# A change to a kernel

A Trainium2 kernel in raw Bass for eight cores. Each change is traced through the code before it is run; then its result is given, and at the end why.

## The inputs

From the reference program:

~~~python
kernel_name = 'mk_seq_postln_d1_jaxref_1024_cd1a77'
~~~

The reference program's inputs, by name, type and shape, before any split over the cores:

~~~text
L0_attn_x: float32 [16, 2048, 1024]
L0_attn_w_qkv: float32 [1024, 3072]
L0_attn_w_out: float32 [2048, 1024]
L0_attn_alpha: float32 [16]
L0_attn_beta: float32 [16]
L0_ffn_w_gate: int32 [3072, 1024]
L0_ffn_w_up: int32 [3072, 1024]
L0_ffn_w_down: int32 [1024, 3072]
~~~

## The kernel

This version passes the check below. Parts that the changes do not touch are left out, as marked.

~~~python
import numpy as np
import ml_dtypes
from contextlib import ExitStack
import concourse.bass as bass
import concourse.mybir as mybir
from concourse.bass_utils import run_bass_kernel_spmd
F32 = mybir.dt.float32
BF16 = mybir.dt.bfloat16
I32 = mybir.dt.int32
AF = mybir.ActivationFunctionType
OP = mybir.AluOpType
NCORE = 8
SEQ = 2
T = 2048
DM = 1024
NH = 16
ST = 512
NST = T // ST
NCH = ST // 128
NJ = DM // 128
NU = 3072 // 128
NCK = NU // 2
NPR = NJ // 2
NSG = SEQ * NST
NR = 6
W_STEPS = 2 * NJ
N_STEPS = NU
NSTEP = NSG * W_STEPS + (NSG - 1) * N_STEPS
S127_2 = float(np.float32(1.0) / (np.float32(127.0) * np.float32(127.0)))
INV_EPS = 1.0e6
CV = {
# ... lines 32 to 38 left out
PE_PRO = ("k0 q0 v0 k1 den0.0 den0.1 q1 v1 k2 den1.0 den1.1 q2 v2 tx0 tx1 k3 "
          "den2.0 den2.1 q3 v3 tx2 tx3 den3.0 den3.1 wp0.5")
PE_CY = ("k0 w0 v0 w1 q0 ty0 ty1 n0.0 den0.0 n0.1 den0.1 ty2 ty3 k1 n1.0 n1.1 v1 q1 "
# ... lines 42 to 44 left out
ACT_PRO = ("cq0 cq1 ek0 cq2 cq3 eq0 cq4 rc0.0 rc0.1 ek1 cq5 cq6 eq1 cq7 "
           "rc1.0 rc1.1 ek2 cq8 cq9 eq2 ex0 ex1 cq10 rc2.0 rc2.1 ek3 cq11 eq3 "
           "ex2 ex3 cwp0 "
           "cwp1 rc3.0 rc3.1 cwp2 cwp3 cwp4 cwp5")
ACT_CY = ("ek0 cwo6 cwo7 sqa0 eq0 sqa1 ey0 ey1 rc0.0 rc0.1 ey2 ey3 ek1 sqb0 eq1 sqb1 "
# ... lines 50 to 52 left out
DVE_PRO = ("kphi0 sk0.0 sk0.1 qphi0 dr0.0 dr0.1 kv0 sv0.0 sv0.1 stc0 nu0.0 "
# ... lines 54 to 58 left out
DVE_CY = ("kphi0 sk0.0 sk0.1 z0.0 z0.1 z0.2 z0.3 kv0 sv0.0 sv0.1 z1.0 z1.1 "
# ... lines 60 to 67 left out
PE_END = ("w0 w1 n0.0 n0.1 n1.0 n1.1 g0 g1 g2 g3 g4 g5 g6 g7 g8 g9 g10 g11 "
          "g12 g13 g14 g15 g16 g17 g18 g19 g20 g21 g22 g23 f0 f1 f2 f3")
ACT_END = ("sqa0 sqa1 s0 s1 sqb0 s2 sqb1 s3 s4 s5 s6 s7 s8 s9 s10 s11 s12 s13 "
           "s14 s15 s16 s17 s18 s19 s20 s21 s22 s23 fsq0 fsq1 fsq2 fsq3")
DVE_END = ("z0.0 z0.1 z0.2 z0.3 z1.0 z1.1 nma0 z1.2 z1.3 nma1 y0 y1 r0.0 r0.1 "
# ... lines 73 to 76 left out
FROM_NEXT = ("k", "v", "q", "den", "ek", "eq", "rc", "kphi", "sk", "kv", "sv",
             "qphi", "dr", "stc", "nu", "of", "cq", "cwp", "wp", "tx",
             "ex")
FROM_LAST = ("n", "r", "nmb", "sqb", "o")
def steps(pro, cyc, end):
    for cy in range(-1, NSG):
        for tok in (pro if cy < 0 else cyc if cy + 1 < NSG else end).split():
            kind = tok.rstrip("0123456789.")
            nums = tok[len(kind):].split(".")
            sg = cy
            if kind in FROM_NEXT:
                sg = cy + 1
            elif kind in FROM_LAST:
                sg = cy - 1
            if 0 <= sg < NSG:
                yield kind, sg, int(nums[0]), int(nums[-1])
def w_step(sg, h2, j):
    return (0 if sg == 0 else W_STEPS + 40 * (sg - 1)) + h2 * NJ + j
def n_step(sg, h2, m):
    return W_STEPS + 40 * sg + (W_STEPS if sg + 1 < NSG else 0) + h2 * NCK + m
def ring_source(n):
    if n < W_STEPS:
        return "w", 0, n // NJ, n % NJ
    sg, r = divmod(n - W_STEPS, 40)
    if sg + 1 < NSG:
        if r < W_STEPS:
            return "w", sg + 1, r // NJ, r % NJ
        r -= W_STEPS
    return "n", sg, r // NCK, r % NCK
def g_last(m):
    return 1 if m % 3 == 2 else 0
def u_last(m):
    return 2 + m % 3
def d_last(i):
    return 2 + i // 2 % 3
def gu_cast(kind, M):
    last = g_last if kind == "g" else u_last
    return M // NCK <= last(M % NCK)
def gu_stored(kind, M):
    last = g_last if kind == "g" else u_last
    return M // NCK == last(M % NCK)
def is_cast(n):
    kind, sg, h2, i = ring_source(n)
    return sg == 0 if kind == "w" else sg <= d_last(h2 * NCK + i)
def is_stored(n):
    kind, sg, h2, i = ring_source(n)
    return sg == (0 if kind == "w" else d_last(h2 * NCK + i))
def ring_loads(n):
    return sum(not is_cast(k) for k in range(n % NR, n + 1, NR))
def gu_loads(kind, M):
    return sum(not gu_cast(kind, k) for k in range(M % 3, M + 1, 3))
def gu_tiles(M):
    for kind in "gu":
        if gu_cast(kind, M):
            yield kind, M, 0
            yield kind, M, 1
def pool_tiles():
    for M in range(3):
        yield from gu_tiles(M)
    for sg in range(NSG):
        for M in range(NCK * sg + 3, min(NCK * sg + 15, NCK * NSG)):
            yield from gu_tiles(M)
        for i in range(N_STEPS):
            if sg <= d_last(i):
                yield "d", sg, i
TILES = list(pool_tiles())
TILE_NO = {t: n for n, t in enumerate(TILES)}
def build_nc():
    nc = bass.Bass("TRN2", target_bir_lowering=False,
                   dynamic_dma_scratch_size=8192)
    x_in = nc.dram_tensor("x", [SEQ, T, DM], F32, kind="ExternalInput").ap()
    wq_in = nc.dram_tensor("wq", [12, 128, 2048], F32,
                           kind="ExternalInput").ap()
    wo_in = nc.dram_tensor("wo", [W_STEPS, 128, 1024], F32,
                           kind="ExternalInput").ap()
    wg_in = nc.dram_tensor("wg", [NCK, 128, 2048], I32,
                           kind="ExternalInput").ap()
    wu_in = nc.dram_tensor("wu", [NCK, 128, 2048], I32,
                           kind="ExternalInput").ap()
    wd_in = nc.dram_tensor("wd", [N_STEPS, 128, 1024], I32,
                           kind="ExternalInput").ap()
    ab_in = nc.dram_tensor("ab", [1, 2 * NH], F32, kind="ExternalInput").ap()
    cv_in = nc.dram_tensor("cv", [128, 8], F32, kind="ExternalInput").ap()
    ident_in = nc.dram_tensor("ident", [128, 128], BF16,
                              kind="ExternalInput").ap()
    bones_in = nc.dram_tensor("bones", [128, 128], BF16,
                              kind="ExternalInput").ap()
    ones1_in = nc.dram_tensor("ones1", [1, 128], F32, kind="ExternalInput").ap()
    out_d = nc.dram_tensor("out", [SEQ, T, DM], F32, kind="ExternalOutput").ap()
    wq_s = nc.dram_tensor("wq_s", [12, 128, 2048], BF16, kind="Internal").ap()
    wg_s = nc.dram_tensor("wg_s", [NCK, 128, 2048], BF16, kind="Internal").ap()
    wu_s = nc.dram_tensor("wu_s", [NCK, 128, 2048], BF16, kind="Internal").ap()
    wo_s = nc.dram_tensor("wo_s", [W_STEPS, 128, 1024], BF16,
                          kind="Internal").ap()
    wd_s = nc.dram_tensor("wd_s", [N_STEPS, 128, 1024], BF16,
# ... lines 172 to 174 left out
    def sb(name, cols, dt, parts=128):
        return e(nc.sbuf_tensor(name, [parts, cols], dt))
# ... lines 177 to 185 left out
    wq_buf = sb("wq_buf", 3 * 2048, BF16)
    wg_buf = sb("wg_buf", 3 * 2048, BF16)
    wu_buf = sb("wu_buf", 3 * 2048, BF16)
    ring = sb("ring", NR * 1024, BF16)
    xT = sb("xT", NJ * ST, BF16)
    work = sb("work", NCH * DM, F32)
# ... lines 192 to 199 left out
    y1T = sb("y1T", NJ * ST, BF16)
    xy = [sb(f"xy{i}", NCH * DM, BF16) for i in range(3)]
    sgb = [sb(f"sgb{i}", ST, BF16) for i in range(4)]
    hbuf = sb("hbuf", NU * ST, BF16)
    junk = sb("junk", DM, BF16)
    pst = sb("pst", 4 * 1024, I32)
    stat = sb("stat", 48, F32)
    for name, (idx, val) in CV.items():
        nc.const_aps.register(F32, val, cv_sb[:, idx:idx + 1])
    A_ps = e(nc.psum_tensor("A_ps", [128, 1024], F32))
    B_ps = e(nc.psum_tensor("B_ps", [128, 1024], F32))
    C_ps = e(nc.psum_tensor("C_ps", [128, 1024], F32))
    D_ps = e(nc.psum_tensor("D_ps", [128, 1024], F32))
    def bank(c):
        return (C_ps, D_ps)[c // 2][:, (c % 2) * 512:(c % 2) * 512 + 512]
    def w_bank(sg, h2, c):
        if sg == NSG - 1 and h2 == 1:
            return f_bank(c // 2, c % 2)
        return bank(c)
    def n_bank(sg, h2, c):
        return w_bank(sg + 1, h2, c)
    def f_bank(c, h2):
        return (A_ps, B_ps, C_ps, D_ps)[c][:, h2 * 512:h2 * 512 + 512]
    def f_tile(i):
        if i < 8:
            return pst[:, i * 512:i * 512 + 512].bitcast(BF16)
        if i < 16:
            return runs[:, (i - 8) * 512:(i - 8) * 512 + 512].bitcast(BF16)
        if i < 22:
            return wq_buf[:, (i - 16) * 1024:(i - 16) * 1024 + 1024]
        return ebuf[:, (i - 22) * 512:(i - 22) * 512 + 512].bitcast(BF16)
    def t_bank(c):
        return bank(c).bitcast(BF16).rearrange("p (j t) -> p j t", j=NJ)
    def t_cols(dst, c):
        return dst.ap().rearrange("p (j t) -> p j t", j=NJ)[
            :, :, c * 128:(c + 1) * 128]
    def sem(name):
        return e(nc.semaphore(name))
    s_const = sem("s_const")
    s_x0 = [sem(f"s_x0{i}") for i in range(NCH)]
    s_ast = [sem(f"s_ast{i}") for i in range(3)]
    s_pst = [sem(f"s_pst{i}") for i in range(4)]
# ... lines 242 to 244 left out
    s_wq = [sem(f"s_wq{i}") for i in range(3)]
    s_wg = [sem(f"s_wg{i}") for i in range(3)]
    s_wu = [sem(f"s_wu{i}") for i in range(3)]
    s_ring = [sem(f"s_ring{i}") for i in range(NR)]
    s_out = sem("s_out")
    s_wdl = sem("s_wdl")
    s_fin = sem("s_fin")
    st_wq = [sem(f"st_wq{i}") for i in range(12)]
    st_wo = [sem(f"st_wo{i}") for i in range(8)]
    st_wg = [sem(f"st_wg{i}") for i in range(12)]
    st_wu = [sem(f"st_wu{i}") for i in range(12)]
    st_wd = [sem(f"st_wd{i}") for i in range(N_STEPS)]
    p_bc = sem("p_bc")
    p_tx = sem("p_tx")
    p_ty = sem("p_ty")
    p_k = sem("p_k")
    p_v = sem("p_v")
    p_q = sem("p_q")
    p_den = sem("p_den")
    p_ring = sem("p_ring")
    p_g = sem("p_g")
    p_u = sem("p_u")
    p_f = sem("p_f")
    g_cast = sem("g_cast")
    a_cast = sem("a_cast")
# ... lines 270 to 281 left out
    v_x0 = sem("v_x0")
    v_ex = sem("v_ex")
# ... lines 284 to 287 left out
    v_q = sem("v_q")
# ... lines 289 to 301 left out
    def cvap(name, parts=128):
        return cv_sb[0:parts, CV[name][0]:CV[name][0] + 1]
    def ast(i):
        return hbuf[:, i % 3 * 4096:i % 3 * 4096 + 4096].bitcast(F32)
    def ring_stored(eng, n):
        kind, sg, h2, i = ring_source(n)
        if is_stored(n) and kind == "w":
            eng.wait_ge(st_wo[(h2 * NJ + i) // 2], 16)
        elif is_stored(n):
            eng.wait_ge(st_wd[h2 * NCK + i], 16)
    def x_t(sg):
        return xT if sg else y1T
    def two(ap):
        return ap.rearrange("p (o t) -> p o t", o=2)
    def q_twice(a, jj):
        return qb[a % 2][:, jj * 512:(jj + 1) * 512].rearrange(
            "p (o t) -> p o t", o=1).broadcast_to([128, 2, 512])
    def ks_runs(jj):
        return runs[:, jj * 2048 + 1024:jj * 2048 + 2048]
    def kv_runs(jj):
        return runs[:, jj * 2048:jj * 2048 + 1024]
    block = e(nc.Block())
    @block.sync
    def _(s):
        for dst, src in ((cv_sb, cv_in), (bones_sb, bones_in),
                         (ident_sb, ident_in), (ones1_sb, ones1_in), (ab_sb, ab_in)):
            s.dma_start(out=dst[:], in_=src).then_inc(s_const, 16)
        def stage_a(i):
            if i >= 3:
                s.wait_ge(a_cast, i - 2)
            for half in range(2):
                src = (wq_in[i][:, half * 1024:half * 1024 + 1024] if i < 12
                       else wo_in[2 * (i - 12) + half])
                s.dma_start(out=ast(i)[:, half * 1024:half * 1024 + 1024],
                            in_=src).then_inc(s_ast[i % 3], 16)
        def stage_p(n):
            if n >= len(TILES):
                return
            if n >= 4:
                s.wait_ge(g_cast, n - 3)
            kind, M, a = TILES[n]
            if kind == "d":
                src = wd_in[a]
            else:
                src = (wg_in if kind == "g" else wu_in)[M % NCK][
                    :, a * 1024:a * 1024 + 1024]
            s.dma_start(out=pst[:, n % 4 * 1024:n % 4 * 1024 + 1024],
                        in_=src).then_inc(s_pst[n % 4], 16)
        def fill_a(i):
            s.wait_ge(a_cast, i + 1)
            if i < 12:
                t = i % 3
                s.dma_start(out=wq_s[i],
                            in_=wq_buf[:, t * 2048:(t + 1) * 2048]).then_inc(
                                st_wq[i], 16)
            else:
                n = 2 * (i - 12)
                s.dma_start(
                    out=wo_s[n:n + 2].rearrange("s p f -> p s f"),
                    in_=ring[:, n % NR * 1024:(n % NR + 2) * 1024].rearrange(
                        "p (s f) -> p s f", s=2)).then_inc(st_wo[n // 2], 16)
            if i + 3 < 20:
                stage_a(i + 3)
        def fill_p(n):
            s.wait_ge(g_cast, n + 1)
            stage_p(n + 4)
        def x_transpose(sg):
            s.wait_ge(s_xbf[sg], 64)
            s.wait_ge(p_q, 4 * sg)
            for c in range(NCH):
                s.dma_start(
                    out=t_cols(xT, c),
                    in_=xy[sg % 3][:, c * DM:(c + 1) * DM].rearrange(
                        "p (j f) -> p j f", j=NJ),
                    transpose=True).then_inc(s_xt, 16)
        def y1_transpose(sg):
            for c in range(NCH):
                s.wait_ge(v_y1, sg * 4 + c + 1)
                s.wait_ge(p_u, NU * sg)
                s.dma_start(
                    out=t_cols(y1T, c),
                    in_=xy[sg % 3][:, c * DM:(c + 1) * DM].rearrange(
                        "p (j f) -> p j f", j=NJ),
                    transpose=True).then_inc(s_yt, 16)
        def load_wq(idx, t):
            i = 3 * (idx % NPR) + t
            s.wait_ge(st_wq[i], 16)
            s.wait_ge((p_k, p_q, p_v)[t], idx)
            s.dma_start(out=wq_buf[:, t * 2048:(t + 1) * 2048],
                        in_=wq_s[i]).then_inc(s_wq[t], 16)
        def load_gu(M):
            sg, m = divmod(M, NCK)
            slot = M % 3
            for kind, buf, src, st, used, done in (
                    ("g", wg_buf, wg_s, st_wg, p_g, s_wg),
                    ("u", wu_buf, wu_s, st_wu, p_u, s_wu)):
                here = buf[:, slot * 2048:(slot + 1) * 2048]
                if gu_cast(kind, M):
                    for a in range(2):
                        fill_p(TILE_NO[kind, M, a])
                    if gu_stored(kind, M):
                        s.dma_start(out=src[m], in_=here).then_inc(st[m], 16)
                else:
                    s.wait_ge(st[m], 16)
                    if gu_stored(kind, M - 3):
                        s.wait_ge(st[(M - 3) % NCK], 16)
                    s.wait_ge(used, 2 * (M - 2))
                    s.dma_start(out=here, in_=src[m]).then_inc(done[slot], 16)
        def load_ring(n):
            kind, sg, h2, i = ring_source(n)
            here = ring[:, n % NR * 1024:(n % NR + 1) * 1024]
            if kind == "w":
                i += h2 * NJ
                if sg == 0:
                    if i % 2 == 1:
                        fill_a(12 + n // 2)
                    return
                s.wait_ge(st_wo[i // 2], 16)
            else:
                i += h2 * NCK
                if sg <= d_last(i):
                    fill_p(TILE_NO["d", sg, i])
                    if sg == d_last(i):
                        s.dma_start(out=wd_s[i], in_=here).then_inc(
                            st_wd[i], 16)
                    return
                s.wait_ge(st_wd[i], 16)
            s.wait_ge(p_ring, n - NR + 1)
            ring_stored(s, n - NR)
            s.dma_start(out=here, in_=(wo_s if kind == "w" else wd_s)[i]
                        ).then_inc(s_ring[n % NR], 16)
        def load_f(i):
            if i == 0:
                s.wait_ge(g_cast, len(TILES))
            elif i == 8:
                s.wait_ge(v_of, 2 * NPR * NSG)
            elif i == 16:
                for used in (p_k, p_q, p_v):
                    s.wait_ge(used, NPR * NSG)
            elif i == 22:
                s.wait_ge(v_q, NPR * NSG)
            s.wait_ge(st_wd[i], 16)
            s.dma_start(out=f_tile(i), in_=wd_s[i]).then_inc(s_wdl, 16)
        def store_last(c):
            r0 = (NST - 1) * ST + c * 128
            s.wait_ge(v_o, 4 * (NSG - 1) + c + 1)
            s.dma_start(out=out_d[SEQ - 1, r0:r0 + 128, :],
                        in_=work[:, c * DM:(c + 1) * DM]).then_inc(s_fin, 16)
        stage_a(0)
        for c in range(NCH):
            s.dma_start(out=work[:, c * DM:(c + 1) * DM],
                        in_=x_in[0, c * 128:c * 128 + 128, :]).then_inc(
                            s_x0[c], 16)
        stage_a(1)
        stage_a(2)
        for i in range(9):
            fill_a(i)
        for i in range(9, 13):
            fill_a(i)
        load_wq(NPR, 0)
        fill_a(13)
        load_wq(NPR, 1)
        load_wq(NPR, 2)
        for n in range(4):
            stage_p(n)
        for i in range(14, 18):
            fill_a(i)
        load_gu(0)
        load_gu(1)
        for kind, sg, a, b in steps("", PE_CY, PE_END):
# ... lines 472 to 489 left out
            elif kind == "g" and a % 2 == 1:
                M = sg * NCK + a // 2 + 3
# ... lines 492 to 500 left out
    def _(g):
        def cast_x(sg):
            sq, st = divmod(sg, NST)
            if sg >= 3:
                g.wait_ge(v_r2, 8 * (sg - 2))
            for c in range(NCH):
                r0 = st * ST + c * 128
                g.dma_start(out=xy[sg % 3][:, c * DM:(c + 1) * DM],
                            in_=x_in[sq, r0:r0 + 128, :]).then_inc(
                                s_xbf[sg], 16)
        def cast(n, dst):
            g.wait_ge(s_pst[n % 4], 16 * (n // 4 + 1))
            g.tensor_copy(dst, pst[:, n % 4 * 1024:n % 4 * 1024 + 1024]
                          ).then_inc(g_cast, 1)
        def cast_gu(M):
            for kind, _, a in gu_tiles(M):
                used, st, buf = ((p_g, st_wg, wg_buf) if kind == "g"
                                 else (p_u, st_wu, wu_buf))
                if M >= 3:
                    g.wait_ge(used, 2 * (M - 2))
                    if gu_stored(kind, M - 3):
                        g.wait_ge(st[(M - 3) % NCK], 16)
                o = M % 3 * 2048 + a * 1024
                cast(TILE_NO[kind, M, a], buf[:, o:o + 1024])
        def cast_d(sg, i):
            n = n_step(sg, 0, 0) + i
            g.wait_ge(p_ring, n - NR + 1)
            ring_stored(g, n - NR)
            cast(TILE_NO["d", sg, i],
                 ring[:, n % NR * 1024:(n % NR + 1) * 1024])
        def store_out(sg):
            sq, st = divmod(sg, NST)
            for c in range(NCH):
                r0 = st * ST + c * 128
                g.wait_ge(v_o, 4 * sg + c + 1)
                g.dma_start(out=out_d[sq, r0:r0 + 128, :],
                            in_=work[:, c * DM:(c + 1) * DM]).then_inc(
                                s_out, 16)
        g.wait_ge(v_q, 2)
        cast_x(1)
        for M in range(3):
            cast_gu(M)
        for sg in range(NSG):
            for M in range(NCK * sg + 3, min(NCK * sg + 15, NCK * NSG)):
                cast_gu(M)
                if sg == 0 and M == 5:
                    cast_x(2)
                if sg and M == NCK * sg + 4:
                    store_out(sg - 1)
                    if sg + 2 < NSG:
                        cast_x(sg + 2)
            for i in range(N_STEPS):
                if sg <= d_last(i):
                    cast_d(sg, i)
        g.wait_ge(s_out, 64 * (NSG - 1))
    @block.tensor
    def _(t):
# ... lines 558 to 561 left out
        def qkv_group(sg, slot, ps):
            for sub in range(2):
                woff = slot * 2048 + sub * 1024
                for ki in range(NJ):
                    m = t.matmul(
                        ps[:, sub * 512:sub * 512 + 512],
                        wq_buf[:, woff + ki * 128:woff + (ki + 1) * 128],
                        x_t(sg)[:, ki * ST:(ki + 1) * ST],
                        start=(ki == 0), stop=(ki == NJ - 1))
            return m
        def transposes(src, c, done):
            for j in range(NJ):
                m = t.transpose(t_bank(c)[:, j, :],
                                src[:, c * DM + j * 128:c * DM + j * 128 + 128],
                                ident_sb[:])
            m.then_inc(done, 1)
        def wq_ready(idx, slot):
            if idx < NPR:
                t.wait_ge(a_cast, 3 * idx + slot + 1)
            else:
                t.wait_ge(s_wq[slot], 16 * (idx - 3))
        def ring_ready(n):
            if n < W_STEPS:
                t.wait_ge(a_cast, 12 + n // 2 + 1)
            elif is_cast(n):
                _, sg, h2, i = ring_source(n)
                t.wait_ge(g_cast, TILE_NO["d", sg, h2 * NCK + i] + 1)
            else:
                t.wait_ge(s_ring[n % NR], 16 * ring_loads(n))
        def unit(wbuf, U, ps):
            woff = (U // 2 % 3) * 2048 + U % 2 * 1024
            for ki in range(NJ):
                m = t.matmul(
                    ps[:, U % 2 * 512:U % 2 * 512 + 512],
                    wbuf[:, woff + ki * 128:woff + (ki + 1) * 128],
                    y1T[:, ki * ST:(ki + 1) * ST],
                    start=(ki == 0), stop=(ki == NJ - 1))
            return m
        for c in range(NCH):
            t.wait_ge(v_x0, c + 1)
            transposes(xy[0], c, p_tx)
        n_kv = n_den = 0
        for kind, sg, a, b in steps(PE_PRO, PE_CY, PE_END):
            idx = sg * NPR + a
            if kind == "k":
# ... lines 607 to 616 left out
                wq_ready(idx, 0)
                qkv_group(sg, 0, A_ps).then_inc(p_k, 1)
            elif kind == "v":
                if idx:
# ... lines 621 to 623 left out
                wq_ready(idx, 2)
                qkv_group(sg, 2, B_ps).then_inc(p_v, 1)
                n_kv += 1
            elif kind == "q":
                t.wait_ge(a_k, idx + 1)
                wq_ready(idx, 1)
                qkv_group(sg, 1, A_ps).then_inc(p_q, 1)
            elif kind == "den":
                t.wait_ge(v_dr, 2 * idx + b + 1)
# ... lines 633 to 650 left out
            elif kind in ("w", "wp"):
# ... lines 652 to 656 left out
                for j in js:
                    n = w_step(sg, h2, j)
                    ring_ready(n)
# ... lines 660 to 685 left out
            elif kind == "n":
                for k in range(6 * b, 6 * b + 6):
                    n = n_step(sg, a, k)
                    ring_ready(n)
# ... lines 690 to 708 left out
            elif kind == "g":
                U = sg * NU + a
                M = U // 2
# ... lines 712 to 720 left out
                if gu_cast("g", M):
                    t.wait_ge(g_cast, TILE_NO["g", M, 1] + 1)
                else:
                    t.wait_ge(s_wg[M % 3], 16 * gu_loads("g", M))
                unit(wg_buf, U, C_ps).then_inc(p_g, 1)
                if a >= 2:
                    t.wait_ge(v_h, U - 1)
                elif sg:
                    t.wait_ge(v_r2, r_done + 2)
                if gu_cast("u", M):
                    t.wait_ge(g_cast, TILE_NO["u", M, 1] + 1)
                else:
                    t.wait_ge(s_wu[M % 3], 16 * gu_loads("u", M))
                unit(wu_buf, U, D_ps).then_inc(p_u, 1)
            elif kind == "f":
                if a == 0:
# ... lines 737 to 753 left out
    def _(s):
# ... lines 755 to 760 left out
        def cast(i, dst):
            s.wait_ge(s_ast[i % 3], 32 * (i // 3 + 1))
            s.activation(dst, ast(i), AF.Copy).then_inc(a_cast, 1)
        n_sq = n_lnv = 0
        for kind, sg, a, b in steps(ACT_PRO, ACT_CY, ACT_END):
            idx = sg * NPR + a
            n = 2 * idx + b
            if kind == "cq":
                pr, t = divmod(a, 3)
                if pr:
                    s.wait_ge((p_k, p_q, p_v)[t], pr)
                    s.wait_ge(st_wq[a - 3], 16)
                cast(a, wq_buf[:, t * 2048:(t + 1) * 2048])
            elif kind == "cwp" or (kind == "cwo" and sg == 0):
                n0 = 2 * a
                if n0 >= NR:
                    s.wait_ge(p_ring, n0 + 2 - NR)
                    s.wait_ge(st_wo[a - 3], 16)
                cast(12 + a, ring[:, n0 % NR * 1024:(n0 % NR + 2) * 1024])
            elif kind == "ex":
                s.wait_ge(p_tx, NCH + a + 1)
                s.activation(t_cols(xT, a), t_bank(a), AF.Copy).then_inc(
                    a_ex, 1)
# ... lines 784 to 854 left out
            elif kind == "s":
                U = sg * NU + a
# ... lines 857 to 863 left out
    def _(v):
# ... lines 865 to 869 left out
        for c in range(NCH + 1):
            if c < NCH:
                v.wait_ge(s_x0[c], 16)
                v.tensor_copy(xy[0][:, c * DM:(c + 1) * DM],
                              work[:, c * DM:(c + 1) * DM]).then_inc(v_x0, 1)
            if c:
                v.wait_ge(p_tx, c)
                v.tensor_copy(t_cols(y1T, c - 1), t_bank(c - 1)).then_inc(
                    v_ex, 1)
# ... lines 879 to 887 left out
        def scans(sg, a, jj, src, dst, kd):
            j = 2 * a + jj
            for dec in range(2):
                sidx = j * 4 + kd * 2 + dec
                v.tensor_tensor_scan(
                    dst[:, dec * 512:(dec + 1) * 512],
                    dcols_sb[:, dec * 8 + j:dec * 8 + j + 1]
                    .broadcast_to([128, 512]),
                    src[:, jj * 512:(jj + 1) * 512],
                    0.0 if sg % NST == 0 else states_sb[:, sidx:sidx + 1],
                    OP.mult, OP.add).then_inc(v_scan, 1)
        n_add = 0
        for kind, sg, a, b in steps(DVE_PRO, DVE_CY, DVE_END):
# ... lines 901 to 953 left out
            elif kind == "z":
                if b == 0:
                    v.wait_ge(p_ring, w_step(sg, a, NJ - 1) + 1)
                    if sg == 0:
                        v.wait_ge(v_x0, NCH)
# ... lines 959 to 988 left out
            elif kind == "h":
                U = sg * NU + a
# ... lines 991 to 1049 left out
    def tile_kmaj(w, t):
        return (w[:, t * 128:(t + 1) * 128].reshape(NJ, 128, 128)
                .transpose(1, 0, 2).reshape(128, NJ * 128))
    wq = np.empty((12, 128, 2048), dtype=np.float32)
    for pr in range(NPR):
# ... lines 1055 to 1059 left out
    for h2 in range(2):
# ... lines 1061 to 1075 left out
    for h2 in range(2):
# ... lines 1077 to 1094 left out
    for name, (idx, val) in CV.items():
# ... lines 1096 to 1110 left out
def kernel(L0_attn_x, L0_attn_w_qkv, L0_attn_w_out, L0_attn_alpha,
           L0_attn_beta, L0_ffn_w_gate, L0_ffn_w_up, L0_ffn_w_down):
    in_maps = make_inputs(L0_attn_x, L0_attn_w_qkv, L0_attn_w_out,
                          L0_attn_alpha, L0_attn_beta, L0_ffn_w_gate,
                          L0_ffn_w_up, L0_ffn_w_down)
    nc = build_nc()
    res = run_bass_kernel_spmd(nc, in_maps, core_ids=list(range(NCORE)))
    out = np.concatenate(
        [np.asarray(r["out"], dtype=np.float32) for r in res.results], axis=0)
    return out.reshape(16, T, DM)
~~~

## The check

Each version is built for the chip and then run in the instruction-level simulator with its race detector on. The run must end, and the outputs must be finite and agree with the reference within bounds. A version can fail by a data race, a semaphore race, a deadlock, NaN or inf, wrong values, a read of memory that it has not written, or a refusal by the build. The simulator fills memory that was never written with NaN and refuses most reads of bytes that still belong to an earlier tile.

## Change 1, to the kernel above

~~~diff
--- before.py
+++ after.py
@@ -42,11 +42,9 @@
          "g0 g1 den1.0 g2 den1.1 g3 k2 g4 g5 v2 g6 g7 q2 g8 g9 g10 den2.0 "
          "k3 g11 den2.1 g12 v3 g13 g14 q3 g15 g16 g17 den3.0 g18 den3.1 "
          "g19 g20 g21 g22 g23")
-ACT_PRO = ("cq0 cq1 ek0 cq2 cq3 eq0 cq4 rc0.0 rc0.1 ek1 cq5 cq6 eq1 cq7 "
-           "rc1.0 rc1.1 ek2 cq8 cq9 eq2 ex0 ex1 cq10 rc2.0 rc2.1 ek3 cq11 eq3 "
-           "ex2 ex3 cwp0 "
-           "cwp1 rc3.0 rc3.1 cwp2 cwp3 cwp4 cwp5")
-ACT_CY = ("ek0 cwo6 cwo7 sqa0 eq0 sqa1 ey0 ey1 rc0.0 rc0.1 ey2 ey3 ek1 sqb0 eq1 sqb1 "
+ACT_PRO = ("ek0 eq0 rc0.0 rc0.1 ek1 eq1 rc1.0 rc1.1 ek2 eq2 ex0 ex1 "
+           "rc2.0 rc2.1 ek3 eq3 ex2 ex3 rc3.0 rc3.1")
+ACT_CY = ("ek0 sqa0 eq0 sqa1 ey0 ey1 rc0.0 rc0.1 ey2 ey3 ek1 sqb0 eq1 sqb1 "
           "s0 s1 rc1.0 s2 rc1.1 s3 ek2 s4 s5 s6 s7 eq2 s8 s9 s10 rc2.0 ek3 "
           "s11 rc2.1 s12 s13 s14 eq3 s15 s16 s17 rc3.0 s18 rc3.1 "
           "s19 s20 s21 s22 s23")
@@ -75,7 +73,7 @@
            "h23 fr0.0 fr0.1 fnm0 fr1.0 fr1.1 fnm1 fo0 fr2.0 fr2.1 fnm2 fo1 "
            "fr3.0 fr3.1 fnm3 fo2 fo3")
 FROM_NEXT = ("k", "v", "q", "den", "ek", "eq", "rc", "kphi", "sk", "kv", "sv",
-             "qphi", "dr", "stc", "nu", "of", "cq", "cwp", "wp", "tx",
+             "qphi", "dr", "stc", "nu", "of", "wp", "tx",
              "ex")
 FROM_LAST = ("n", "r", "nmb", "sqb", "o")
 def steps(pro, cyc, end):
@@ -122,25 +120,18 @@
     kind, sg, h2, i = ring_source(n)
     return sg == (0 if kind == "w" else d_last(h2 * NCK + i))
 def ring_loads(n):
-    return sum(not is_cast(k) for k in range(n % NR, n + 1, NR))
+    return 16 * sum(is_cast(k) == is_cast(n) for k in range(n % NR, n + 1, NR))
 def gu_loads(kind, M):
-    return sum(not gu_cast(kind, k) for k in range(M % 3, M + 1, 3))
-def gu_tiles(M):
-    for kind in "gu":
-        if gu_cast(kind, M):
-            yield kind, M, 0
-            yield kind, M, 1
-def pool_tiles():
-    for M in range(3):
-        yield from gu_tiles(M)
-    for sg in range(NSG):
-        for M in range(NCK * sg + 3, min(NCK * sg + 15, NCK * NSG)):
-            yield from gu_tiles(M)
-        for i in range(N_STEPS):
-            if sg <= d_last(i):
-                yield "d", sg, i
-TILES = list(pool_tiles())
-TILE_NO = {t: n for n, t in enumerate(TILES)}
+    return 16 * sum(gu_cast(kind, k) == gu_cast(kind, M)
+                    for k in range(M % 3, M + 1, 3))
+def gu_stores(kind, M):
+    return 16 * sum(gu_stored(kind, k) for k in range(M % 3, M + 1, 3))
+def store_head(n):
+    return n - n % 2 if ring_source(n)[0] == "w" else n
+def ring_stores(n):
+    n = store_head(n)
+    return 16 * sum(is_stored(k) and store_head(k) == k
+                    for k in range(n % NR, n + 1, NR))
 def build_nc():
     nc = bass.Bass("TRN2", target_bir_lowering=False,
                    dynamic_dma_scratch_size=8192)
@@ -202,7 +193,7 @@
     sgb = [sb(f"sgb{i}", ST, BF16) for i in range(4)]
     hbuf = sb("hbuf", NU * ST, BF16)
     junk = sb("junk", DM, BF16)
-    pst = sb("pst", 4 * 1024, I32)
+    fbuf = sb("fbuf", 8 * 1024, BF16)
     stat = sb("stat", 48, F32)
     for name, (idx, val) in CV.items():
         nc.const_aps.register(F32, val, cv_sb[:, idx:idx + 1])
@@ -222,7 +213,7 @@
         return (A_ps, B_ps, C_ps, D_ps)[c][:, h2 * 512:h2 * 512 + 512]
     def f_tile(i):
         if i < 8:
-            return pst[:, i * 512:i * 512 + 512].bitcast(BF16)
+            return fbuf[:, i * 1024:i * 1024 + 1024]
         if i < 16:
             return runs[:, (i - 8) * 512:(i - 8) * 512 + 512].bitcast(BF16)
         if i < 22:
@@ -237,8 +228,6 @@
         return e(nc.semaphore(name))
     s_const = sem("s_const")
     s_x0 = [sem(f"s_x0{i}") for i in range(NCH)]
-    s_ast = [sem(f"s_ast{i}") for i in range(3)]
-    s_pst = [sem(f"s_pst{i}") for i in range(4)]
     s_xbf = [sem(f"s_xbf{i}") for i in range(NSG)]
     s_xt = sem("s_xt")
     s_yt = sem("s_yt")
@@ -246,14 +235,17 @@
     s_wg = [sem(f"s_wg{i}") for i in range(3)]
     s_wu = [sem(f"s_wu{i}") for i in range(3)]
     s_ring = [sem(f"s_ring{i}") for i in range(NR)]
+    c_wq = [sem(f"c_wq{i}") for i in range(3)]
+    c_wg = [sem(f"c_wg{i}") for i in range(3)]
+    c_wu = [sem(f"c_wu{i}") for i in range(3)]
+    c_ring = [sem(f"c_ring{i}") for i in range(NR)]
     s_out = sem("s_out")
     s_wdl = sem("s_wdl")
     s_fin = sem("s_fin")
-    st_wq = [sem(f"st_wq{i}") for i in range(12)]
-    st_wo = [sem(f"st_wo{i}") for i in range(8)]
-    st_wg = [sem(f"st_wg{i}") for i in range(12)]
-    st_wu = [sem(f"st_wu{i}") for i in range(12)]
-    st_wd = [sem(f"st_wd{i}") for i in range(N_STEPS)]
+    st_wq = [sem(f"st_wq{i}") for i in range(3)]
+    st_wg = [sem(f"st_wg{i}") for i in range(3)]
+    st_wu = [sem(f"st_wu{i}") for i in range(3)]
+    st_ring = [sem(f"st_ring{i}") for i in range(NR)]
     p_bc = sem("p_bc")
     p_tx = sem("p_tx")
     p_ty = sem("p_ty")
@@ -265,8 +257,6 @@
     p_g = sem("p_g")
     p_u = sem("p_u")
     p_f = sem("p_f")
-    g_cast = sem("g_cast")
-    a_cast = sem("a_cast")
     a_ex = sem("a_ex")
     a_ey = sem("a_ey")
     a_dec = sem("a_dec")
@@ -279,7 +269,6 @@
     a_lnv = sem("a_lnv")
     a_rsta = sem("a_rsta")
     a_rstb = sem("a_rstb")
-    v_x0 = sem("v_x0")
     v_ex = sem("v_ex")
     v_dec = sem("v_dec")
     v_dc = sem("v_dc")
@@ -301,14 +290,32 @@
     v_o = sem("v_o")
     def cvap(name, parts=128):
         return cv_sb[0:parts, CV[name][0]:CV[name][0] + 1]
-    def ast(i):
-        return hbuf[:, i % 3 * 4096:i % 3 * 4096 + 4096].bitcast(F32)
+    def ring_landed(eng, n):
+        eng.wait_ge((c_ring if is_cast(n) else s_ring)[n % NR], ring_loads(n))
+    def gu_landed(eng, kind, M):
+        if kind == "g":
+            done = c_wg if gu_cast(kind, M) else s_wg
+        else:
+            done = c_wu if gu_cast(kind, M) else s_wu
+        eng.wait_ge(done[M % 3], gu_loads(kind, M))
+    def wq_landed(eng, idx, t):
+        if idx < NPR:
+            eng.wait_ge(c_wq[t], 16 * (idx + 1))
+        else:
+            eng.wait_ge(s_wq[t], 16 * (idx - 3))
+    def wq_stored(eng, i):
+        eng.wait_ge(st_wq[i % 3], 16 * (i // 3 + 1))
+    def gu_kept(eng, kind, m):
+        M = (g_last(m) if kind == "g" else u_last(m)) * NCK + m
+        eng.wait_ge((st_wg if kind == "g" else st_wu)[m % 3],
+                    gu_stores(kind, M))
     def ring_stored(eng, n):
-        kind, sg, h2, i = ring_source(n)
-        if is_stored(n) and kind == "w":
-            eng.wait_ge(st_wo[(h2 * NJ + i) // 2], 16)
-        elif is_stored(n):
-            eng.wait_ge(st_wd[h2 * NCK + i], 16)
+        if is_stored(n):
+            eng.wait_ge(st_ring[store_head(n) % NR], ring_stores(n))
+    def wo_kept(eng, i):
+        ring_stored(eng, w_step(0, i // NJ, i % NJ))
+    def wd_kept(eng, i):
+        ring_stored(eng, n_step(d_last(i), i // NCK, i % NCK))
     def x_t(sg):
         return xT if sg else y1T
     def two(ap):
@@ -326,45 +333,18 @@
         for dst, src in ((cv_sb, cv_in), (bones_sb, bones_in),
                          (ident_sb, ident_in), (ones1_sb, ones1_in), (ab_sb, ab_in)):
             s.dma_start(out=dst[:], in_=src).then_inc(s_const, 16)
-        def stage_a(i):
-            if i >= 3:
-                s.wait_ge(a_cast, i - 2)
-            for half in range(2):
-                src = (wq_in[i][:, half * 1024:half * 1024 + 1024] if i < 12
-                       else wo_in[2 * (i - 12) + half])
-                s.dma_start(out=ast(i)[:, half * 1024:half * 1024 + 1024],
-                            in_=src).then_inc(s_ast[i % 3], 16)
-        def stage_p(n):
-            if n >= len(TILES):
-                return
-            if n >= 4:
-                s.wait_ge(g_cast, n - 3)
-            kind, M, a = TILES[n]
-            if kind == "d":
-                src = wd_in[a]
-            else:
-                src = (wg_in if kind == "g" else wu_in)[M % NCK][
-                    :, a * 1024:a * 1024 + 1024]
-            s.dma_start(out=pst[:, n % 4 * 1024:n % 4 * 1024 + 1024],
-                        in_=src).then_inc(s_pst[n % 4], 16)
-        def fill_a(i):
-            s.wait_ge(a_cast, i + 1)
-            if i < 12:
-                t = i % 3
-                s.dma_start(out=wq_s[i],
-                            in_=wq_buf[:, t * 2048:(t + 1) * 2048]).then_inc(
-                                st_wq[i], 16)
-            else:
-                n = 2 * (i - 12)
-                s.dma_start(
-                    out=wo_s[n:n + 2].rearrange("s p f -> p s f"),
-                    in_=ring[:, n % NR * 1024:(n % NR + 2) * 1024].rearrange(
-                        "p (s f) -> p s f", s=2)).then_inc(st_wo[n // 2], 16)
-            if i + 3 < 20:
-                stage_a(i + 3)
-        def fill_p(n):
-            s.wait_ge(g_cast, n + 1)
-            stage_p(n + 4)
+        def store_wq(i):
+            wq_landed(s, i // 3, i % 3)
+            s.dma_start(out=wq_s[i],
+                        in_=wq_buf[:, i % 3 * 2048:(i % 3 + 1) * 2048]).then_inc(
+                            st_wq[i % 3], 16)
+        def store_wo(n):
+            for k in (n, n + 1):
+                ring_landed(s, k)
+            s.dma_start(
+                out=wo_s[n:n + 2].rearrange("s p f -> p s f"),
+                in_=ring[:, n % NR * 1024:(n % NR + 2) * 1024].rearrange(
+                    "p (s f) -> p s f", s=2)).then_inc(st_ring[n % NR], 16)
         def x_transpose(sg):
             s.wait_ge(s_xbf[sg], 64)
             s.wait_ge(p_q, 4 * sg)
@@ -385,7 +365,9 @@
                     transpose=True).then_inc(s_yt, 16)
         def load_wq(idx, t):
             i = 3 * (idx % NPR) + t
-            s.wait_ge(st_wq[i], 16)
+            wq_stored(s, i)
+            if idx == NPR:
+                wq_stored(s, 9 + t)
             s.wait_ge((p_k, p_q, p_v)[t], idx)
             s.dma_start(out=wq_buf[:, t * 2048:(t + 1) * 2048],
                         in_=wq_s[i]).then_inc(s_wq[t], 16)
@@ -397,14 +379,13 @@
                     ("u", wu_buf, wu_s, st_wu, p_u, s_wu)):
                 here = buf[:, slot * 2048:(slot + 1) * 2048]
                 if gu_cast(kind, M):
-                    for a in range(2):
-                        fill_p(TILE_NO[kind, M, a])
                     if gu_stored(kind, M):
-                        s.dma_start(out=src[m], in_=here).then_inc(st[m], 16)
+                        gu_landed(s, kind, M)
+                        s.dma_start(out=src[m], in_=here).then_inc(st[slot], 16)
                 else:
-                    s.wait_ge(st[m], 16)
+                    gu_kept(s, kind, m)
                     if gu_stored(kind, M - 3):
-                        s.wait_ge(st[(M - 3) % NCK], 16)
+                        gu_kept(s, kind, (M - 3) % NCK)
                     s.wait_ge(used, 2 * (M - 2))
                     s.dma_start(out=here, in_=src[m]).then_inc(done[slot], 16)
         def load_ring(n):
@@ -414,58 +395,43 @@
                 i += h2 * NJ
                 if sg == 0:
                     if i % 2 == 1:
-                        fill_a(12 + n // 2)
+                        store_wo(n - 1)
                     return
-                s.wait_ge(st_wo[i // 2], 16)
+                wo_kept(s, i)
             else:
                 i += h2 * NCK
                 if sg <= d_last(i):
-                    fill_p(TILE_NO["d", sg, i])
                     if sg == d_last(i):
+                        ring_landed(s, n)
                         s.dma_start(out=wd_s[i], in_=here).then_inc(
-                            st_wd[i], 16)
+                            st_ring[n % NR], 16)
                     return
-                s.wait_ge(st_wd[i], 16)
+                wd_kept(s, i)
             s.wait_ge(p_ring, n - NR + 1)
             ring_stored(s, n - NR)
             s.dma_start(out=here, in_=(wo_s if kind == "w" else wd_s)[i]
                         ).then_inc(s_ring[n % NR], 16)
         def load_f(i):
-            if i == 0:
-                s.wait_ge(g_cast, len(TILES))
-            elif i == 8:
+            if i == 8:
                 s.wait_ge(v_of, 2 * NPR * NSG)
             elif i == 16:
                 for used in (p_k, p_q, p_v):
                     s.wait_ge(used, NPR * NSG)
             elif i == 22:
                 s.wait_ge(v_q, NPR * NSG)
-            s.wait_ge(st_wd[i], 16)
+            wd_kept(s, i)
             s.dma_start(out=f_tile(i), in_=wd_s[i]).then_inc(s_wdl, 16)
         def store_last(c):
             r0 = (NST - 1) * ST + c * 128
             s.wait_ge(v_o, 4 * (NSG - 1) + c + 1)
             s.dma_start(out=out_d[SEQ - 1, r0:r0 + 128, :],
                         in_=work[:, c * DM:(c + 1) * DM]).then_inc(s_fin, 16)
-        stage_a(0)
-        for c in range(NCH):
-            s.dma_start(out=work[:, c * DM:(c + 1) * DM],
-                        in_=x_in[0, c * 128:c * 128 + 128, :]).then_inc(
-                            s_x0[c], 16)
-        stage_a(1)
-        stage_a(2)
-        for i in range(9):
-            fill_a(i)
-        for i in range(9, 13):
-            fill_a(i)
-        load_wq(NPR, 0)
-        fill_a(13)
-        load_wq(NPR, 1)
-        load_wq(NPR, 2)
-        for n in range(4):
-            stage_p(n)
-        for i in range(14, 18):
-            fill_a(i)
+        for i in range(12):
+            store_wq(i)
+        for t in range(3):
+            load_wq(NPR, t)
+        for n in range(0, NR, 2):
+            store_wo(n)
         load_gu(0)
         load_gu(1)
         for kind, sg, a, b in steps("", PE_CY, PE_END):
@@ -508,26 +474,41 @@
                 g.dma_start(out=xy[sg % 3][:, c * DM:(c + 1) * DM],
                             in_=x_in[sq, r0:r0 + 128, :]).then_inc(
                                 s_xbf[sg], 16)
-        def cast(n, dst):
-            g.wait_ge(s_pst[n % 4], 16 * (n // 4 + 1))
-            g.tensor_copy(dst, pst[:, n % 4 * 1024:n % 4 * 1024 + 1024]
-                          ).then_inc(g_cast, 1)
+        def cast_x0():
+            for c in range(NCH):
+                g.dma_start(out=xy[0][:, c * DM:(c + 1) * DM],
+                            in_=x_in[0, c * 128:c * 128 + 128, :]).then_inc(
+                                s_x0[c], 16)
+        def cast_wq(i):
+            pr, t = divmod(i, 3)
+            if pr:
+                g.wait_ge((p_k, p_q, p_v)[t], pr)
+                wq_stored(g, i - 3)
+            g.dma_start(out=wq_buf[:, t * 2048:(t + 1) * 2048],
+                        in_=wq_in[i]).then_inc(c_wq[t], 16)
         def cast_gu(M):
-            for kind, _, a in gu_tiles(M):
-                used, st, buf = ((p_g, st_wg, wg_buf) if kind == "g"
-                                 else (p_u, st_wu, wu_buf))
+            slot = M % 3
+            for kind, buf, src, used, done in (
+                    ("g", wg_buf, wg_in, p_g, c_wg),
+                    ("u", wu_buf, wu_in, p_u, c_wu)):
+                if not gu_cast(kind, M):
+                    continue
                 if M >= 3:
                     g.wait_ge(used, 2 * (M - 2))
                     if gu_stored(kind, M - 3):
-                        g.wait_ge(st[(M - 3) % NCK], 16)
-                o = M % 3 * 2048 + a * 1024
-                cast(TILE_NO[kind, M, a], buf[:, o:o + 1024])
-        def cast_d(sg, i):
-            n = n_step(sg, 0, 0) + i
-            g.wait_ge(p_ring, n - NR + 1)
-            ring_stored(g, n - NR)
-            cast(TILE_NO["d", sg, i],
-                 ring[:, n % NR * 1024:(n % NR + 1) * 1024])
+                        gu_kept(g, kind, (M - 3) % NCK)
+                g.dma_start(out=buf[:, slot * 2048:(slot + 1) * 2048],
+                            in_=src[M % NCK]).then_inc(done[slot], 16)
+        def cast_ring(n):
+            if not is_cast(n):
+                return
+            kind, sg, h2, i = ring_source(n)
+            if n >= NR:
+                g.wait_ge(p_ring, n - NR + 1)
+                ring_stored(g, n - NR)
+            src = wo_in[h2 * NJ + i] if kind == "w" else wd_in[h2 * NCK + i]
+            g.dma_start(out=ring[:, n % NR * 1024:(n % NR + 1) * 1024],
+                        in_=src).then_inc(c_ring[n % NR], 16)
         def store_out(sg):
             sq, st = divmod(sg, NST)
             for c in range(NCH):
@@ -536,22 +517,36 @@
                 g.dma_start(out=out_d[sq, r0:r0 + 128, :],
                             in_=work[:, c * DM:(c + 1) * DM]).then_inc(
                                 s_out, 16)
-        g.wait_ge(v_q, 2)
+        cast_x0()
+        for i in range(6):
+            cast_wq(i)
         cast_x(1)
+        for i in range(6, 9):
+            cast_wq(i)
+        for n in range(NR):
+            cast_ring(n)
+        for i in range(9, 12):
+            cast_wq(i)
         for M in range(3):
             cast_gu(M)
-        for sg in range(NSG):
-            for M in range(NCK * sg + 3, min(NCK * sg + 15, NCK * NSG)):
-                cast_gu(M)
-                if sg == 0 and M == 5:
+        for kind, sg, a, b in steps("", PE_CY, PE_END):
+            if kind == "w":
+                for j in range(NJ):
+                    cast_ring(w_step(sg, a, j) + NR)
+            elif kind == "n":
+                for m in range(6 * b, 6 * b + 6):
+                    if n_step(sg, a, m) + NR < NSTEP:
+                        cast_ring(n_step(sg, a, m) + NR)
+            elif kind == "g" and a % 2 == 1:
+                M = sg * NCK + a // 2 + 3
+                if M < NSG * NCK:
+                    cast_gu(M)
+                if sg == 0 and a == 5:
                     cast_x(2)
-                if sg and M == NCK * sg + 4:
+                if sg and a == 3:
                     store_out(sg - 1)
                     if sg + 2 < NSG:
                         cast_x(sg + 2)
-            for i in range(N_STEPS):
-                if sg <= d_last(i):
-                    cast_d(sg, i)
         g.wait_ge(s_out, 64 * (NSG - 1))
     @block.tensor
     def _(t):
@@ -575,19 +570,6 @@
                                 src[:, c * DM + j * 128:c * DM + j * 128 + 128],
                                 ident_sb[:])
             m.then_inc(done, 1)
-        def wq_ready(idx, slot):
-            if idx < NPR:
-                t.wait_ge(a_cast, 3 * idx + slot + 1)
-            else:
-                t.wait_ge(s_wq[slot], 16 * (idx - 3))
-        def ring_ready(n):
-            if n < W_STEPS:
-                t.wait_ge(a_cast, 12 + n // 2 + 1)
-            elif is_cast(n):
-                _, sg, h2, i = ring_source(n)
-                t.wait_ge(g_cast, TILE_NO["d", sg, h2 * NCK + i] + 1)
-            else:
-                t.wait_ge(s_ring[n % NR], 16 * ring_loads(n))
         def unit(wbuf, U, ps):
             woff = (U // 2 % 3) * 2048 + U % 2 * 1024
             for ki in range(NJ):
@@ -598,7 +580,7 @@
                     start=(ki == 0), stop=(ki == NJ - 1))
             return m
         for c in range(NCH):
-            t.wait_ge(v_x0, c + 1)
+            t.wait_ge(s_x0[c], 16)
             transposes(xy[0], c, p_tx)
         n_kv = n_den = 0
         for kind, sg, a, b in steps(PE_PRO, PE_CY, PE_END):
@@ -614,19 +596,19 @@
                     t.wait_ge(v_dc, 1)
                 else:
                     t.wait_ge(a_q, idx)
-                wq_ready(idx, 0)
+                wq_landed(t, idx, 0)
                 qkv_group(sg, 0, A_ps).then_inc(p_k, 1)
             elif kind == "v":
                 if idx:
                     t.wait_ge(v_kv, idx)
                 if n_den:
                     t.wait_ge(a_ln, n_den)
-                wq_ready(idx, 2)
+                wq_landed(t, idx, 2)
                 qkv_group(sg, 2, B_ps).then_inc(p_v, 1)
                 n_kv += 1
             elif kind == "q":
                 t.wait_ge(a_k, idx + 1)
-                wq_ready(idx, 1)
+                wq_landed(t, idx, 1)
                 qkv_group(sg, 1, A_ps).then_inc(p_q, 1)
             elif kind == "den":
                 t.wait_ge(v_dr, 2 * idx + b + 1)
@@ -656,7 +638,7 @@
                     js = range(6, NJ)
                 for j in js:
                     n = w_step(sg, h2, j)
-                    ring_ready(n)
+                    ring_landed(t, n)
                     if h2 == 0:
                         t.wait_ge(v_of, 8 * sg + j + 1)
                     for dec in range(2):
@@ -686,7 +668,7 @@
             elif kind == "n":
                 for k in range(6 * b, 6 * b + 6):
                     n = n_step(sg, a, k)
-                    ring_ready(n)
+                    ring_landed(t, n)
                     for half in range(2):
                         kt = 2 * k + half
                         for c in range(NCH):
@@ -718,19 +700,13 @@
                     t.wait_ge(a_sil, U - 1)
                 elif sg:
                     t.wait_ge(v_r2, r_done)
-                if gu_cast("g", M):
-                    t.wait_ge(g_cast, TILE_NO["g", M, 1] + 1)
-                else:
-                    t.wait_ge(s_wg[M % 3], 16 * gu_loads("g", M))
+                gu_landed(t, "g", M)
                 unit(wg_buf, U, C_ps).then_inc(p_g, 1)
                 if a >= 2:
                     t.wait_ge(v_h, U - 1)
                 elif sg:
                     t.wait_ge(v_r2, r_done + 2)
-                if gu_cast("u", M):
-                    t.wait_ge(g_cast, TILE_NO["u", M, 1] + 1)
-                else:
-                    t.wait_ge(s_wu[M % 3], 16 * gu_loads("u", M))
+                gu_landed(t, "u", M)
                 unit(wu_buf, U, D_ps).then_inc(p_u, 1)
             elif kind == "f":
                 if a == 0:
@@ -758,26 +734,11 @@
         s.activation(dtmp_sb[:], dtmp_sb[:], AF.Relu,
                      bias=cvap("neg_eps8", 1)).then_inc(a_dec, 1)
         s.activation(ebuf[0:1, 0:2 * NH], ab_sb[:], AF.Exp).then_inc(a_dec, 1)
-        def cast(i, dst):
-            s.wait_ge(s_ast[i % 3], 32 * (i // 3 + 1))
-            s.activation(dst, ast(i), AF.Copy).then_inc(a_cast, 1)
         n_sq = n_lnv = 0
         for kind, sg, a, b in steps(ACT_PRO, ACT_CY, ACT_END):
             idx = sg * NPR + a
             n = 2 * idx + b
-            if kind == "cq":
-                pr, t = divmod(a, 3)
-                if pr:
-                    s.wait_ge((p_k, p_q, p_v)[t], pr)
-                    s.wait_ge(st_wq[a - 3], 16)
-                cast(a, wq_buf[:, t * 2048:(t + 1) * 2048])
-            elif kind == "cwp" or (kind == "cwo" and sg == 0):
-                n0 = 2 * a
-                if n0 >= NR:
-                    s.wait_ge(p_ring, n0 + 2 - NR)
-                    s.wait_ge(st_wo[a - 3], 16)
-                cast(12 + a, ring[:, n0 % NR * 1024:(n0 % NR + 2) * 1024])
-            elif kind == "ex":
+            if kind == "ex":
                 s.wait_ge(p_tx, NCH + a + 1)
                 s.activation(t_cols(xT, a), t_bank(a), AF.Copy).then_inc(
                     a_ex, 1)
@@ -867,15 +828,9 @@
                         OP.add).then_inc(v_dec, 1)
         v.wait_ge(p_bc, 1)
         v.tensor_copy(dbc_sb[:], A_ps[:, 0:2 * NH]).then_inc(v_dc, 1)
-        for c in range(NCH + 1):
-            if c < NCH:
-                v.wait_ge(s_x0[c], 16)
-                v.tensor_copy(xy[0][:, c * DM:(c + 1) * DM],
-                              work[:, c * DM:(c + 1) * DM]).then_inc(v_x0, 1)
-            if c:
-                v.wait_ge(p_tx, c)
-                v.tensor_copy(t_cols(y1T, c - 1), t_bank(c - 1)).then_inc(
-                    v_ex, 1)
+        for c in range(NCH):
+            v.wait_ge(p_tx, c + 1)
+            v.tensor_copy(t_cols(y1T, c), t_bank(c)).then_inc(v_ex, 1)
         v.wait_ge(v_dc, 1)
         for dec in range(2):
             for hd in range(2):
@@ -955,7 +910,8 @@
                 if b == 0:
                     v.wait_ge(p_ring, w_step(sg, a, NJ - 1) + 1)
                     if sg == 0:
-                        v.wait_ge(v_x0, NCH)
+                        for c in range(NCH):
+                            v.wait_ge(s_x0[c], 16)
                     else:
                         v.wait_ge(s_xbf[sg], 64)
                     if sg > 1:
~~~

### Trace

1. Hunks in order.
- ACT_PRO and ACT_CY lose the `cq`, `cwp` and `cwo` tokens, and FROM_NEXT loses `cq` and `cwp`.
- `ring_loads` and `gu_loads` become byte-free counts times 16. `gu_stores`, `store_head` and `ring_stores` are new; the tile lists go.
- `pst` (4*1024 I32) becomes `fbuf` (8*1024 BF16), and `f_tile` reads `fbuf` for i < 8.
- Semaphores: `s_ast`, `s_pst`, `g_cast`, `a_cast`, `v_x0`, `st_wo`, `st_wd` go. `c_wq`, `c_wg`, `c_wu`, `c_ring` arrive; `st_*` become per slot.
- New wait helpers: `ring_landed`, `gu_landed`, `wq_landed`, `wq_stored`, `gu_kept`, `wo_kept`, `wd_kept`.
- Sync: `stage_a`, `stage_p`, `fill_a`, `fill_p` are replaced by `store_wq` and `store_wo`; the prologue is rewritten.
- GpSimd: casting DMAs from DRAM straight into `wq_buf`, `wg_buf`, `wu_buf`, `ring`, `xy[0]`.
- PE, ACT and DVE: waits renamed; ACT casts and the DVE copy into `xy[0]` are removed.

2. Are the new casting DMAs legal and does space hold? F32 or I32 DRAM to BF16 SBUF is issued from `g`, and the Trainium skill's DMA page puts a casting DMA on GpSimd only. Shapes agree: `wq_in[i]` is [128, 2048] into 2048 columns, `wo_in[...]` and `wd_in[...]` are [128, 1024] into one ring slot. `pst` was 16384 bytes per partition and `fbuf` is 8*1024*2 = 16384. No growth.

3. Who writes `xy[0]` now? `cast_x0` issues four DMAs, each with its own `s_x0[c]`. PE waits `t.wait_ge(s_x0[c], 16)` before `transposes(xy[0], c, p_tx)`, and DVE's `z` for sg 0 waits all four. The `work` tile loses its first load; the residual for sg 0 is guarded through `xy`. The full 16 means landed, by the DMA page. Closed by those waits.

4. Can `c_wq[t]` be met by the wrong increments? `cast_wq(3)` waits `p_k >= 1` and `wq_stored(g, 0)`, that is `st_wq[0] >= 16`. The store of 0 itself waits `c_wq[0] >= 16`. So increment 2 starts only after increment 1 is complete; last, `cast_wq(9)` waits `p_k >= 3` and `st_wq[0] >= 48`. `load_wq(4, 0)` waits `st_wq[0] >= 16`, then `wq_stored(s, 9)` = 64, and `p_k >= 4`. Slots reused only after both readers.

5. Does the prologue circle? GpSimd issues wq 0..8 (wq 6 needs `p_k >= 2` and the store of wq 3), then ring 0..5 without waits, then wq 9..11 (`p_k, p_q, p_v >= 3`). Sync stores wq 0..11 in that order. PE's `k3 q3 v3` precede `wp0.5` in PE_PRO. No edge returns from the ring to wq here.

6. The gate and up slots: M = 0 has `g_last(0)` = 0, so it is cast and stored; `gu_landed` wants `c_wg[0] >= 16`. M = 3 on GpSimd, at sg 0, a = 1: waits `p_g >= 2`, and `gu_kept(g, "g", 0)` wants `st_wg[0] >= gu_stores("g", 0)` = 16. The store comes from `load_gu(0)` in sync's prologue. A middle one, M = 14: slot 2, m = 2, `g_last` = 1, stored at M = 14. Each wait names a store that sync issues, per `load_gu`.

7. Ring slots, writing side. `cast_ring(n)` for n = 0..5 is unconditional. In the loop, `cast_ring(w_step(sg, a, j) + NR)` at `w0`, sg 0 gives n = 6..13. n = 6 waits `p_ring >= 1` and `ring_stored(g, 0)`: `st_ring[0] >= 16`, given by `store_wo(0)`. n = 7 waits on `store_head(1)` = 0: the same 16. n = 8..11 wait on stores 2 and 4, also in sync's prologue. n = 12 waits `p_ring >= 7` and `ring_stored(g, 6)`: `ring_stores(6)` counts k = 0 and 6, so `st_ring[0] >= 32`.

8. Who issues the store of pair 6? The new prologue is `for n in range(0, NR, 2): store_wo(n)`, so pairs 0, 2, 4 only. Pairs 6, 8, 10 must come from sync's loop through `load_ring`, whose calls lie in left-out lines that the diff leaves unaltered. The printed old code constrains them. The old prologue ran `fill_a(12)`, `fill_a(13)`, then `for i in range(14, 18): fill_a(i)`. With `n = 2 * (i - 12)` these stored pairs 0, 2, 4, 6, 8, 10.

9. Could the old loop also have called `load_ring` with n = 7, 9, 11? `load_ring` has no guard against it: for sg 0 and odd i it runs `fill_a(12 + n // 2)`. n = 7 would run `fill_a(15)` a second time: store pair 6 again, raise `st_wo[3]` to 32, and call `stage_a(18)` again, writing the `hbuf` staging slot and adding 32 more to `s_ast[0]`. `s_ast` waits are exact multiples, and slot 0 of the ring could already hold pair 12. That does not fit a passing version. So the unaltered loop reaches `load_ring` for sg 0 only from n = 12 on, which matches PE's `wp0.5` taking j = 0..5 and its later `js = range(6, NJ)`.

10. Follow it in the new version. Sync stores pairs 0, 2, 4; then the loop's first ring calls are n = 12 and 13. n = 13 leads to `store_wo(12)`, which does `ring_landed(s, 12)`: `c_ring[0] >= ring_loads(12)` = 16 * 3 (k = 0, 6, 12) = 48. Cast 12 has to supply the third 16. GpSimd is held before cast 12 at `st_ring[0] >= 32`. `st_ring[0]` stands at 16, and its next increment is `store_wo(12)` itself. Each waits on the other. PE then stops at the step for n = 12 on `c_ring[0] >= 48`, and everything downstream stops too.

11. Could another store raise `st_ring[0]`? Only a `wd` store in slot 0 later in the same sync and GpSimd order, behind both blocked instructions. No.

12. Remaining places, briefly. `load_f(0)` drops its `g_cast` wait, but `fbuf` has no other writer. `wd_kept(s, i)` names the final stored step of each i. ACT's removed `cq` waits had only guarded the casts, and the removed `hbuf` staging had no other reader.

13. Weighing. The casts, counts and slot reuse agree among themselves; the fault is the prologue covering pairs 0..4 where the one before covered 0..10, while the loop was left as it was. It binds on every schedule, since no alternative increment exists. The remaining doubt is that the loop lines are left out, though the double `fill_a` argument fixes their start. The forecast is a hang at ring step 12.

Verdict before the run: it deadlocks (chance of passing: 14 in 100).

### Result

The version deadlocked.

~~~text
DeadlockException: Deadlock detected!
simulate(): machine quiescent with 5 timeline(s) still parked — deadlock:
  Core 0: PL waits for SP, SP waits for PL.
  Core 0: PL is stuck at I-1648 (EventSemaphore, just before kernel.py:510): st_ring0 (Sem157) is 16 and must be >= 32. SP I-105 (DMACopy, kernel.py:344) would add 16, but comes 2 instructions after I-103, where SP is stuck.
  Core 0: SP is stuck at I-103 (EventSemaphore, just before kernel.py:344): c_ring0 (Sem139) is 32 and must be >= 48. PL I-1649 (DMACopy, kernel.py:510) would add 16, but comes 1 instruction after I-1648, where PL is stuck; 16 more instructions would add to it.
  Core 0: PE is stuck at I-2587 (EventSemaphore, just before kernel.py:659): c_ring0 (Sem139) is 32 and must be >= 48. PL I-1649 (DMACopy, kernel.py:510) would add 16, but comes 1 instruction after I-1648, where PL is stuck; 16 more instructions would add to it.
  Core 0: DVE is stuck at I-12953 (EventSemaphore, just after kernel.py:847): p_ring (Sem170) is 12 and must be >= 16. PE I-2595 (Matmult, kernel.py:659) would add 1, but comes 8 instructions after I-2587, where PE is stuck; 283 more instructions would add to it.
  Core 0: ACT is stuck at I-11289 (EventSemaphore, just before kernel.py:784): v_nma (Sem199) is 0 and must be >= 1. DVE I-12963 (TensorScalarPtr, kernel.py:934) would add 1, but comes 10 instructions after I-12953, where DVE is stuck; 15 more instructions would add to it.
~~~

## Trying a fix

Step 10 found this: PL holds cast 12 at `st_ring0` 16 of 32, while SP sits in `store_wo(12)` at `c_ring0` 32 of 48. The prologue must also store pairs 6, 8 and 10, as step 8 counted.

~~~diff
--- before.py
+++ after.py
@@ -431,5 +431,5 @@
         for t in range(3):
             load_wq(NPR, t)
-        for n in range(0, NR, 2):
+        for n in range(0, 2 * NR, 2):
             store_wo(n)
         load_gu(0)
~~~

`store_wo(6)` needs casts 6 and 7, which need only `p_ring` 1 and 2 and the store of pair 0; PE reaches 6 in `wp0.5`. Pair 10 needs no more than 6, so the prologue ends, and cast 12 finds `st_ring0` at 32. The new stores delay `load_gu(0)`, which none of them needs. The risk left is a later fault in the rewritten counts or in the unprinted loop lines, hidden so far by the early stop. Chance of passing: 83 in 100.

The patched version passed the check.

The run confirms that storing pairs 6, 8 and 10 in the prologue ends the hang and that no second fault lay behind it in the simulator; the patched version was not run on a chip. It is a cure: the missing copies into `wo_s` are made, and no part of the change is given up. `load_gu(0)` now follows the three added stores. That PE reaches 6 in `wp0.5` rests on left-out lines.

## Why change 1 failed

The code gives the rule: each queue runs in order, so when two queues each stop at a wait whose remaining increments sit behind the other's wait, neither is met. Before the change, `fill_a(14)` to `fill_a(17)` in the prologue issued the stores of pairs 4 to 10; the changed prologue stopped after pair 4, while the unaltered loop still began at pair 12. A chip would hang too (not run); the Trainium skill's hang page lists unsatisfiable semaphore waits as a cause.

The trace in hindsight. The forecast before the first run was right. Step 10 decided it, resting on step 9, which inferred where the left-out sync loop starts; the deadlock message settles that doubt, since sync had gone on to pair 12 without storing pair 6.

Step 11 is false in "Only a `wd` store in slot 0 later". `d_last` puts the stores at steps 112 + i (i mod 6 = 0, 1), 152 + i (2, 3) and 192 + i (4, 5), which are all slots 4 and 5, so no `wd` store touches `st_ring[0]`. The step's answer, that no other store can release the wait, holds. Step 6's claim about every sync store also leans on partly left-out loop lines.

To carry over. When a change rewrites a prologue of DMA stores ahead of an unaltered loop, list which indices the old prologue covered and check that the new prologue and the loop still cover every index that a wait counts, since a skipped store can leave a wait that counts it unmet.
